# A change to a kernel

A Trainium2 kernel in raw Bass. Each change is traced through the code before it is run; then its result is given, and at the end why.

## The inputs

The reference program's inputs, by name, type and shape:

~~~text
x: float32 [128, 64, 512]
adj: float32 [64, 64]
L0_gnn_bias: float32 [512]
L1_gnn_W_lang: float32 [512, 512]
L1_gnn_W_grav: float32 [512, 512]
L1_gnn_W_V: float32 [512, 512]
L1_gnn_W_O: float32 [512, 512]
L1_gnn_gate_logit: float32 []
L1_gnn_log_sigma: float32 []
~~~

## The kernel

This version passes the check below. Parts that the changes do not touch are left out, as marked.

~~~python
import concourse.bass as bass
from concourse import mybir
from contextlib import ExitStack
def bass_two_layer_graph_resnorm(
    nc: bass.Bass,
    x: bass.AP,
    adj: bass.AP,
    bias: bass.AP,
    w_lang: bass.AP,
    w_grav: bass.AP,
    w_v: bass.AP,
    w_o: bass.AP,
    gate_logit: bass.AP,
    log_sigma: bass.AP,
    out: bass.AP,
):
    fp32 = mybir.dt.float32
    fp32r = mybir.dt.float32r
    ALU = mybir.AluOpType
    ACT = mybir.ActivationFunctionType
    B, N, D = x.shape
    R = 128
    NP = 4
    NG = B * N // (R * NP)
    DC = D // R
    GT = NP * R
    LN_EPS = 1e-5
    EPS = 1e-8
    L, G = 0, 1
    NBLK = DC * (DC + 1) // 2
    ROW_AT = [i * DC - i * (i - 1) // 2 for i in range(DC)]
    PROJ = [(L, 3), (L, 0), (L, 2), (L, 1), (G, 3), (G, 0), (G, 2), (G, 1)] + [("u", p) for p in range(NP)]
    NPROJ = len(PROJ)
    NRING = 3
    NSETUP = 2 * DC + 2 * DC
    assert NG % 2 == 0 and NPROJ % NRING == 0
    def ring_of(k):
        return (NSETUP + k) % NRING
    x_v = x.rearrange("(g p b) n f -> g (b n) p f", p=NP, b=2)
    out_v = out.rearrange("(g p b) n f -> g (b n) p f", p=NP, b=2)
    ctx = ExitStack()
    with ctx:
        def sb(name, shape, dt=fp32):
            return ctx.enter_context(nc.sbuf_tensor(name, shape, dt))
        def pb(name):
            return ctx.enter_context(nc.psum_tensor(name, [R, 512], fp32))
        def sem(name):
            return ctx.enter_context(nc.semaphore(name))
# ... lines 49 to 55 left out
        bias_bc = sb("bias_bc", [R, D])
# ... lines 57 to 64 left out
        M_hi = sb("M_hi", [R, DC, D], fp32r)
        M_lo = sb("M_lo", [R, DC, D], fp32r)
        x_sb = sb("x_sb", [R, NP, D])
        x_hi = sb("x_hi", [R, NP, D], fp32r)
        x_lo = sb("x_lo", [R, NP, D], fp32r)
# ... lines 70 to 74 left out
        u_hi = sb("u_hi", [R, NP, D], fp32r)
        u_lo = sb("u_lo", [R, NP, D], fp32r)
        P_sb = [sb(f"P_sb{q}", [R, 2, 2, R]) for q in range(2)]
# ... lines 78 to 83 left out
        X_g = sb("X_g", [R, 2, R])
        K_l = sb("K_l", [R, 2, R])
        K_sb = sb("K_sb", [R, 2, R])
        KT_hi = sb("KT_hi", [R, 2, R], fp32r)
        KT_lo = sb("KT_lo", [R, 2, R], fp32r)
        sq = [sb(f"sq{q}", [R, 2, 2]) for q in range(2)]
        sq_floor = [sb(f"sq_floor{q}", [R, 2, 2]) for q in range(2)]
        norms = [sb(f"norms{q}", [R, 2, 2]) for q in range(2)]
# ... lines 92 to 112 left out
        def half(view, k):
            return view[:, k * DC * D:(k + 1) * DC * D].rearrange("p (c d) -> p c d", c=DC)
        W_hi = [half(yT_w[0], 0), half(yT_w[0], 1), u_hi[:, :, :], hT_hi[1][:, :, :]]
        W_lo = [half(yT_w[1], 0), half(yT_w[1], 1), u_lo[:, :, :], hT_lo[1][:, :, :]]
        ring = [pb(f"ring{i}") for i in range(NRING)]
        bank_x = pb("bank_x")
# ... lines 119 to 121 left out
        bank_r = pb("bank_r")
        hT_banks = [bank_x, bank_k, bank_pt, bank_r]
        p_ps = bank_p[:, :].rearrange("r (p s c) -> r p s c", p=2, s=2)
        pt_ps = bank_pt[:, :].rearrange("r (p s c) -> r p s c", p=2, s=2)
        row_ps = bank_r[:, :].rearrange("r (s p c) -> r s p c", p=2, s=2)
        kt_ps = bank_pt[:, 0:2 * R].rearrange("r (p c) -> r p c", p=2)
        w_loaded = [sem(f"w_loaded{i}") for i in range(4)]
        adj_zeroed = sem("adj_zeroed")
        adj_loaded = sem("adj_loaded")
        bias_loaded = sem("bias_loaded")
# ... lines 132 to 138 left out
        w_lo_done = sem("w_lo_done")
        setup_done = sem("setup_done")
        setup_hi = sem("setup_hi")
        setup_split = sem("setup_split")
        x0_loaded = [sem(f"x0_loaded{c}") for c in range(2)]
        x_loaded = sem("x_loaded")
        x_hi_done = sem("x_hi_done")
        x_lo_done = sem("x_lo_done")
        l0_done = sem("l0_done")
        y_added = sem("y_added")
# ... lines 149 to 161 left out
        p_copied = sem("p_copied")
# ... lines 163 to 179 left out
        kt_done = sem("kt_done")
        kt_hi_done = sem("kt_hi_done")
        kt_split = sem("kt_split")
# ... lines 183 to 189 left out
        o_ready = sem("o_ready")
        stored = [sem(f"stored{p}") for p in range(NP)]
        block = ctx.enter_context(nc.Block())
        def parts(hi, lo, hi2, lo2):
            return [(hi, hi2), (hi, lo2), (lo, hi2)]
        def settle(engine):
            engine.nop(nofuse=True)
        @block.sync
        def _(sp):
            sp.wait_ge(adj_zeroed, 1)
            for b in range(2):
                s = slice(b * N, (b + 1) * N)
                sp.dma_start(adj_bd[s, s], adj).then_inc(adj_loaded, 16)
            for c in range(2):
                s = slice(2 * c, 2 * c + 2)
                sp.dma_start(x_sb[:, s, :], x_v[0][:, s, :]).then_inc(x0_loaded[c], 16)
            sp.dma_start(w_raw[0][:, :, :], w_lang.rearrange("(c p) d -> p c d", p=R)).then_inc(w_loaded[0], 16)
            sp.dma_start(gates[:, 0:1], gate_logit.partition_broadcast(R)).then_inc(gates_loaded, 16)
            sp.dma_start(gates[:, 1:2], log_sigma.partition_broadcast(R)).then_inc(gates_loaded, 16)
            sp.dma_start(bias_bc[:, :], bias.partition_broadcast(R)).then_inc(bias_loaded, 16)
            for i, w in ((1, w_grav), (2, w_v)):
                sp.dma_start(w_raw[i][:, :, :], w.rearrange("(c p) d -> p c d", p=R)).then_inc(w_loaded[i], 16)
            sp.wait_ge(w_lo_done, DC)
            sp.dma_start(w_raw[0][:, :, :], w_o.rearrange("(c p) d -> p c d", p=R)).then_inc(w_loaded[3], 16)
            sp.wait_ge(x_lo_done, NP)
            sp.dma_start(x_sb[:, :, :], x_v[1]).then_inc(x_loaded, 16)
            def load(g):
                sp.wait_ge(x_lo_done, NP * g)
                sp.dma_start(x_sb[:, :, :], x_v[g]).then_inc(x_loaded, 16)
            def store(g):
                for p in range(NP):
                    sp.wait_ge(o_ready, NP * g + p + 1)
                    sp.dma_start(out_v[g][:, p, :], o_sb[:, p, :]).then_inc(stored[p], 16)
            load(2)
            with sp.Fori(1, NG - 2, 1) as g:
                load(g + 2)
                store(g - 1)
            store(NG - 3)
            store(NG - 2)
            store(NG - 1)
            for p in range(NP):
                sp.wait_ge(stored[p], 16 * NG)
        @block.tensor
        def _(pe):
            def layer0(g, p):
                pe.wait_ge(x_lo_done, NP * g + p + 1)
                if p >= 2:
                    pe.wait_ge(y_added, NP * g + p - 1)
                elif p == 1 and not (isinstance(g, int) and g < 2):
                    pe.wait_ge(p_copied, 2 * g - 2)
                bank = (bank_x, bank_p)[p % 2]
                for n, (w, r) in enumerate(parts(mix_hi, mix_lo, x_hi, x_lo)):
                    last = pe.matmul(bank[:, :], w[:, :], r[:, p, :], start=n == 0, stop=n == 2)
                last.then_inc(l0_done, 1)
            def transpose_h(g, par, p):
                pe.wait_ge(h_ready, NP * g + p + 1)
                if p == 0:
                    pe.wait_ge(y_added, NP * g + 3)
                elif isinstance(g, int) and g < 2:
                    pass
                elif p == 2:
                    pe.wait_ge(kt_split, 2 * g - 2)
                else:
                    pe.wait_ge(z_added, NP * g - NP)
                for c in range(DC):
                    last = pe.transpose(hT_banks[p][:, c * R:(c + 1) * R], h_sb[par][:, p, c * R:(c + 1) * R], ident[:, :])
                last.then_inc(hT_done, 1)
            def project(g, par, k):
                kind, j = PROJ[k]
                if k == 0:
                    pe.wait_ge(hT_split, NP * g + NP)
                if isinstance(g, int) and g == 0 and k < NRING:
                    pe.wait_ge(setup_split, NSETUP - NRING + 1 + k)
                else:
                    pe.wait_ge(proj_split, NPROJ * g + k - NRING + 1)
                bank = ring[ring_of(k)]
                if kind == "u":
                    s = slice(j * R, (j + 1) * R)
                    terms = [(a[:, i, s], b[:, i, :]) for i in range(DC)
                             for a, b in parts(hT_hi[par], hT_lo[par], M_hi, M_lo)]
                else:
                    terms = [(a[:, ROW_AT[i] + j - i, :], b[:, i, :]) for i in range(j + 1)
                             for a, b in parts(T_hi[kind], T_lo[kind], hT_hi[par], hT_lo[par])]
                for n, (a, b) in enumerate(terms):
                    last = pe.matmul(bank[:, :], a, b, start=n == 0, stop=n == len(terms) - 1)
                last.then_inc(proj_done, 1)
            def gram(g, par, q):
                pe.wait_ge(proj_split, NPROJ * g + 2 * DC)
                if q:
                    pe.wait_ge(p_copied, 2 * g + q)
                elif isinstance(g, int) and g == NG - 1:
                    pe.wait_ge(p_copied, 2 * g)
                else:
                    pe.wait_ge(y_added, NP * g + 2 * NP)
                for pp in range(2):
                    s = slice((2 * q + pp) * R, (2 * q + pp + 1) * R)
                    terms = [(a[:, i, s], b[:, i, :, s]) for i in range(DC)
                             for a, b in parts(hT_hi[par], hT_lo[par], yT_hi, yT_lo)]
                    for n, (a, b) in enumerate(terms):
                        last = pe.matmul(p_ps[:, pp, :, :], a, b, start=n == 0, stop=n == len(terms) - 1)
                last.then_inc(gram_done, 1)
            def transpose_p(g, q):
                d = 2 * g + q
                pe.wait_ge(p_copied, d + 1)
                if q:
                    pe.wait_ge(s2_done, d)
                for pp in range(2):
                    for s in (L, G):
                        last = pe.transpose(pt_ps[:, pp, s, :], P_sb[q][:, pp, s, :], ident[:, :])
                last.then_inc(pt_done, 1)
                pe.wait_ge(cols_ready, d + 1)
                if q:
                    pe.wait_ge(x0_done, d)
                for s, col in ((L, norms[q][:, 1, :]), (G, sq[q][:, G, :])):
                    for pp in range(2):
                        last = pe.transpose(row_ps[:, s, pp, :], col[:, pp:pp + 1].to_broadcast([R, R]), ident[:, :])
                last.then_inc(rows_done, 1)
            def transpose_k(g, q):
                pe.wait_ge(k_done, 2 * g + q + 1)
                pe.wait_ge(s2_done, 2 * g + 2)
                if q:
                    pe.wait_ge(kt_split, 2 * g + 1)
                for pp in range(2):
                    last = pe.transpose(kt_ps[:, pp, :], K_sb[:, pp, :], ident[:, :])
                last.then_inc(kt_done, 1)
            def apply_k(g, p):
                pe.wait_ge(kt_split, 2 * g + p // 2 + 1)
                pe.wait_ge(proj_split, NPROJ * g + 2 * DC + p + 1)
                if p == 1:
                    pe.wait_ge(x0_done, 2 * g + 2)
                elif p >= 2:
                    pe.wait_ge(z_added, NP * g + p - 1)
                bank = (bank_k, bank_r)[p % 2]
                for n, (a, b) in enumerate(parts(KT_hi, KT_lo, u_hi, u_lo)):
                    last = pe.matmul(bank[:, :], a[:, p % 2, :], b[:, p, :], start=n == 0, stop=n == 2)
                last.then_inc(ku_done, 1)
            def step(g, par, tail=True):
                project(g, par, 0)
                if tail:
                    transpose_p(g - 1, 0)
                project(g, par, 1)
                project(g, par, 2)
                project(g, par, 3)
                if tail:
                    transpose_p(g - 1, 1)
                project(g, par, 4)
                if tail:
                    transpose_k(g - 1, 0)
                project(g, par, 5)
                project(g, par, 6)
                if tail:
                    apply_k(g - 1, 0)
                    apply_k(g - 1, 1)
                project(g, par, 7)
                if tail:
                    transpose_k(g - 1, 1)
                layer0(g + 1, 0)
                layer0(g + 1, 1)
                project(g, par, 8)
                if tail:
                    apply_k(g - 1, 2)
                    apply_k(g - 1, 3)
                layer0(g + 1, 2)
                layer0(g + 1, 3)
                project(g, par, 9)
                project(g, par, 10)
                gram(g, par, 0)
                transpose_h(g + 1, 1 - par, 0)
                transpose_h(g + 1, 1 - par, 1)
                project(g, par, 11)
                transpose_h(g + 1, 1 - par, 2)
                transpose_h(g + 1, 1 - par, 3)
                gram(g, par, 1)
            at = 0
            def setup(cols, terms, split_before=None):
                nonlocal at
                if at >= NRING:
                    pe.wait_ge(setup_split, at - NRING + 1)
                for n, (a, b) in enumerate(terms):
                    if split_before is not None and n % 3 == 0:
                        pe.wait_ge(w_lo_done, split_before + n // 3 + 1)
                    last = pe.matmul(ring[at % NRING][:, 0:cols], a, b, start=n == 0, stop=n == len(terms) - 1)
                last.then_inc(setup_done, 1)
                at += 1
            pe.wait_ge(mix_steps, 6)
            for s in (L, G):
                layer0(0, 2 * s)
                layer0(0, 2 * s + 1)
                for i in range(DC):
                    setup(D - i * R, [(a[:, e, i * R:(i + 1) * R], b[:, e, i * R:D]) for e in range(DC)
                                      for a, b in parts(W_hi[s], W_lo[s], W_hi[s], W_lo[s])],
                          DC * s if i == 0 else None)
            pe.wait_ge(w_loaded[3], 16)
            for e in range(DC):
                pe.wait_ge(setup_split, at - NRING + 1)
                for f in range(DC):
                    last = pe.transpose(ring[at % NRING][:, f * R:(f + 1) * R],
                                        w_raw[0][:, f, e * R:(e + 1) * R], ident[:, :])
                last.then_inc(setup_done, 1)
                at += 1
                transpose_h(0, 0, e)
            pe.wait_ge(w_lo_done, 3 * DC)
            pe.wait_ge(setup_split, at)
            for i in range(DC):
                setup(D, [(a[:, e, i * R:(i + 1) * R], b[:, e, :]) for e in range(DC)
                          for a, b in parts(W_hi[2], W_lo[2], W_hi[3], W_lo[3])])
            step(0, 0, tail=False)
            step(1, 1)
            with pe.Fori(2, NG - 2, 2) as g:
                step(g, 0)
                step(g + 1, 1)
# ... lines 401 to 407 left out
            transpose_p(g - 1, 1)
            project(g, 1, 4)
            transpose_k(g - 1, 0)
            project(g, 1, 5)
            project(g, 1, 6)
            apply_k(g - 1, 0)
            apply_k(g - 1, 1)
            project(g, 1, 7)
            transpose_k(g - 1, 1)
            project(g, 1, 8)
            gram(g, 1, 0)
            apply_k(g - 1, 2)
            apply_k(g - 1, 3)
            gram(g, 1, 1)
            pe.wait_ge(kt_split, 2 * g)
            pe.wait_ge(z_added, NP * g)
            transpose_p(g, 0)
            project(g, 1, 9)
            project(g, 1, 10)
            transpose_p(g, 1)
            project(g, 1, 11)
            transpose_k(g, 0)
            apply_k(g, 0)
            apply_k(g, 1)
            transpose_k(g, 1)
            apply_k(g, 2)
            apply_k(g, 3)
        def proj_dst(k, which):
            kind, j = PROJ[k]
            if kind == "u":
                return (u_hi, u_lo)[which][:, j, :]
            return (yT_hi, yT_lo)[which][:, j, kind, :]
        @block.scalar
        def _(act):
            def copy(dst, src, scale=1.0):
                return act.activation(dst, src, ACT.Copy, scale=scale)
            def split_x(g, c):
                if isinstance(g, int) and g == 0:
                    act.wait_ge(x0_loaded[c], 16)
                elif c == 0:
                    act.wait_ge(x_loaded, 16 * g)
                    act.wait_ge(l0_done, NP * g)
                s = slice(2 * c, 2 * c + 2)
                copy(x_hi[:, s, :], x_sb[:, s, :]).then_inc(x_hi_done, 1)
            def normalise_h(g, par, p):
                act.wait_ge(y_scale, 2 * g + p // 2 + 1)
                act.activation(h_sb[par][:, p, :], h_sb[par][:, p, :], ACT.Identity, scale=y_rs[:, p:p + 1],
                               bias=y_nb[:, p:p + 1]).then_inc(h_ready, 1)
            def hi_hT(g, par, p):
                act.wait_ge(hT_done, NP * g + p + 1)
                copy(hT_hi[par][:, :, p * R:(p + 1) * R],
                     hT_banks[p][:, :].rearrange("p (c r) -> p c r", c=DC)).then_inc(hT_hi_done, 1)
            def hi_proj(g, k):
                act.wait_ge(proj_done, NPROJ * g + k + 1)
                copy(proj_dst(k, 0), ring[ring_of(k)][:, :]).then_inc(proj_hi, 1)
            def copy_p(g, q):
                act.wait_ge(gram_done, 2 * g + q + 1)
                if not (isinstance(g, int) and g == 0):
                    act.wait_ge(s2_done, 2 * g + q - 1)
                copy(P_sb[q][:, :, :, :], p_ps).then_inc(p_copied, 1)
            def exp_g(g, q):
                act.wait_ge(negd_done, 2 * g + q + 1)
                for pp in range(2):
                    last = act.activation(E_g[:, pp, :], negd[:, pp, :], ACT.Exp, scale=neg_inv[:, 0:1],
                                          bias=exp_bias[q][:, pp:pp + 1])
                last.then_inc(exp_done, 1)
            def scale_l(g, q):
                act.wait_ge(coef_done, 2 * g + q + 1)
                for pp in range(2):
                    last = act.activation(K_l[:, pp, :], X_l[:, pp, :], ACT.Copy, scale=coef[:, pp:pp + 1])
                last.then_inc(kl_done, 1)
            def hi_kt(g, q):
                act.wait_ge(kt_done, 2 * g + q + 1)
                copy(KT_hi[:, :, :], kt_ps).then_inc(kt_hi_done, 1)
            def normalise_out(g, p):
                act.wait_ge(z_scale, 2 * g + p // 2 + 1)
                act.activation(o_sb[:, p, :], o_sb[:, p, :], ACT.Identity, scale=z_rs[:, p:p + 1],
                               bias=z_nb[:, p:p + 1]).then_inc(o_ready, 1)
            def step(g, par, tail=True):
                split_x(g + 1, 0)
# ... lines 488 to 527 left out
            def hi_weight(i):
                act.wait_ge(w_loaded[i], 16)
                for c in range(DC):
                    copy(W_hi[i][:, c, :], w_raw[i][:, c, :]).then_inc(w_hi_done, 1)
            def hi_row(s, i):
                at = DC * s + i
                act.wait_ge(setup_done, at + 1)
                bank = ring[at % NRING]
                last = copy(T_hi[s][:, ROW_AT[i], :], bank[:, 0:R])
                if i < DC - 1:
                    last = copy(T_hi[s][:, ROW_AT[i] + 1:ROW_AT[i] + DC - i, :],
                                bank[:, R:D - i * R].rearrange("p (b c) -> p b c", c=R), scale=2.0)
                last.then_inc(setup_hi, 1)
            act.wait_ge(mix_steps, 4)
            copy(mix_hi[:, :], mix[:, :]).then_inc(mix_steps, 1)
            split_x(0, 0)
            split_x(0, 1)
            hi_weight(0)
            act.wait_ge(gates_loaded, 32)
            act.activation(gate_e[:, 0:1], gates[:, 0:1], ACT.Exp, scale=-1.0)
            act.activation(gate_e[:, 1:2], gates[:, 1:2], ACT.Exp).then_inc(gate_exp, 1)
            hi_weight(1)
            for i in range(DC):
                hi_row(L, i)
            normalise_h(0, 0, 0)
            normalise_h(0, 0, 1)
            hi_weight(2)
            for i in range(DC):
                hi_row(G, i)
            normalise_h(0, 0, 2)
            normalise_h(0, 0, 3)
            for dst in (W_hi[3], M_hi[:, :, :]):
                for i in range(DC):
                    at = (2 if dst is W_hi[3] else 3) * DC + i
                    act.wait_ge(setup_done, at + 1)
                    copy(dst[:, i, :], ring[at % NRING][:, :]).then_inc(setup_hi, 1)
                    if dst is W_hi[3]:
                        hi_hT(0, 0, i)
            step(0, 0, tail=False)
            step(1, 1)
            with act.Fori(2, NG - 2, 2) as g:
                step(g, 0)
                step(g + 1, 1)
# ... lines 571 to 578 left out
            exp_g(g - 1, 1)
            hi_proj(g, 4)
            hi_kt(g - 1, 0)
            scale_l(g - 1, 1)
            hi_proj(g, 5)
            hi_proj(g, 6)
            hi_proj(g, 7)
            hi_kt(g - 1, 1)
            normalise_out(g - 1, 0)
            normalise_out(g - 1, 1)
            copy_p(g, 0)
            hi_proj(g, 8)
            copy_p(g, 1)
            exp_g(g, 0)
            normalise_out(g - 1, 2)
            hi_proj(g, 9)
            scale_l(g, 0)
            normalise_out(g - 1, 3)
            hi_proj(g, 10)
            exp_g(g, 1)
            scale_l(g, 1)
            hi_proj(g, 11)
            hi_kt(g, 0)
            hi_kt(g, 1)
            for p in range(NP):
                normalise_out(g, p)
        @block.vector
        def _(dve):
            def add_y(g, par, q):
                duo = (2 * q, 2 * q + 1)
                for p in duo:
                    dve.wait_ge(l0_done, NP * g + p + 1)
                    dve.tensor_tensor(h_sb[par][:, p, :], (bank_x, bank_p)[p % 2][:, :], bias_bc[:, :],
                                      ALU.add).then_inc(y_added, 1)
                for p in duo:
                    dve.wait_ge(y_added, NP * g + p + 1)
                    dve.bn_stats(y_bn[:, p, :], h_sb[par][:, p, :]).then_inc(y_counted, 1)
                dve.wait_ge(y_counted, NP * g + 2 * q + 2)
                settle(dve)
                for p in duo:
                    last = dve.bn_aggr(y_mv[:, p, :], y_bn[:, p, :])
                last.then_inc(y_stats, 1)
            def lo_hT(g, par, p):
                dve.wait_ge(hT_hi_done, NP * g + p + 1)
                s = slice(p * R, (p + 1) * R)
                dve.tensor_tensor(hT_lo[par][:, :, s], hT_banks[p][:, :].rearrange("p (c r) -> p c r", c=DC),
                                  hT_hi[par][:, :, s], ALU.subtract).then_inc(hT_split, 1)
            def lo_proj(g, k):
                dve.wait_ge(proj_hi, NPROJ * g + k + 1)
                dve.tensor_tensor(proj_dst(k, 1), ring[ring_of(k)][:, :], proj_dst(k, 0),
                                  ALU.subtract).then_inc(proj_split, 1)
            def diagonals(g, q):
                dve.wait_ge(p_copied, 2 * g + q + 1)
                if q:
                    dve.wait_ge(sq_done, 2 * g + q)
                for pp in range(2):
                    for s in (L, G):
                        last = dve.tensor_tensor_reduce(
                            out=diag_scr[:, 2 * pp + s, :], in0=P_sb[q][:, pp, s, :], in1=ident[:, :], scale=1.0,
                            scalar=0.0, op0=ALU.mult, op1=ALU.add, accum_out=sq[q][:, s, pp:pp + 1])
                last.then_inc(sq_done, 1)
            def similarities(g, q):
                d = 2 * g + q
                dve.wait_ge(pt_done, d + 1)
                dve.tensor_tensor(S2[:, :, :, :], pt_ps, P_sb[q][:, :, :, :], ALU.add).then_inc(s2_done, 1)
                dve.wait_ge(rows_done, d + 1)
                dve.wait_ge(s2_done, d + 1)
                dve.scalar_tensor_tensor(negd[:, :, :], S2[:, :, G, :], -1.0, row_ps[:, G, :, :], ALU.mult,
                                         ALU.add).then_inc(negd_done, 1)
                dve.scalar_tensor_tensor(X0[:, :, :], S2[:, :, L, :], 0.0, row_ps[:, L, :, :], ALU.max,
                                         ALU.mult).then_inc(x0_done, 1)
                dve.wait_ge(x0_done, d + 1)
                for pp in range(2):
                    last = dve.tensor_tensor_reduce(
                        out=X_l[:, pp, :], in0=X0[:, pp, :], in1=mask[:, :], scale=1.0, scalar=0.0,
                        op0=ALU.mult, op1=ALU.add, accum_out=sums[:, pp:pp + 1])
                last.then_inc(xl_done, 1)
            def coefficients(g, q):
                d = 2 * g + q
                dve.wait_ge(exp_done, d + 1)
                for pp in range(2):
                    last = dve.scalar_tensor_tensor(X_g[:, pp, :], E_g[:, pp, :], 1.0, mask[:, :], ALU.min, ALU.mult,
                                                    accum_out=sums[:, 2 + pp:3 + pp])
                last.then_inc(xg_done, 1)
                dve.wait_ge(xg_done, d + 1)
                dve.wait_ge(xl_done, d + 1)
                dve.tensor_tensor(dens[:, :], sums[:, :], floors[q][:, :], ALU.max).then_inc(dens_done, 1)
                dve.wait_ge(dens_done, d + 1)
                dve.reciprocal(recs[:, :], dens[:, :]).then_inc(recs_done, 1)
                dve.wait_ge(recs_done, d + 1)
                dve.tensor_tensor(coef[:, :], recs[:, :], mixw[:, :], ALU.mult).then_inc(coef_done, 1)
            def combine(g, q):
                dve.wait_ge(coef_done, 2 * g + q + 1)
                dve.wait_ge(kl_done, 2 * g + q + 1)
                for pp in range(2):
                    last = dve.scalar_tensor_tensor(K_sb[:, pp, :], X_g[:, pp, :], coef[:, 2 + pp:3 + pp],
                                                    K_l[:, pp, :], ALU.mult, ALU.add)
                last.then_inc(k_done, 1)
            def lo_kt(g, q):
                dve.wait_ge(kt_hi_done, 2 * g + q + 1)
                dve.tensor_tensor(KT_lo[:, :, :], kt_ps, KT_hi[:, :, :], ALU.subtract).then_inc(kt_split, 1)
            def add_z(g, par, q):
                duo = (2 * q, 2 * q + 1)
                for p in duo:
                    dve.wait_ge(ku_done, NP * g + p + 1)
                    if not (isinstance(g, int) and g == 0):
                        dve.wait_ge(stored[p], 16 * g)
                    dve.tensor_tensor(o_sb[:, p, :], (bank_k, bank_r)[p % 2][:, :], h_sb[par][:, p, :],
                                      ALU.add).then_inc(z_added, 1)
                for p in duo:
                    dve.wait_ge(z_added, NP * g + p + 1)
                    dve.bn_stats(z_bn[:, p, :], o_sb[:, p, :]).then_inc(z_counted, 1)
                dve.wait_ge(z_counted, NP * g + 2 * q + 2)
                settle(dve)
                for p in duo:
                    last = dve.bn_aggr(z_mv[:, p, :], z_bn[:, p, :])
                last.then_inc(z_stats, 1)
            def step(g, par, tail=True):
                if tail:
                    diagonals(g - 1, 1)
                lo_proj(g, 0)
                if tail:
                    similarities(g - 1, 0)
                lo_proj(g, 1)
                if tail:
                    coefficients(g - 1, 0)
                lo_proj(g, 2)
                if tail:
                    combine(g - 1, 0)
                lo_proj(g, 3)
                if tail:
                    similarities(g - 1, 1)
                    coefficients(g - 1, 1)
                    lo_kt(g - 1, 0)
                lo_proj(g, 4)
                if tail:
                    combine(g - 1, 1)
                lo_proj(g, 5)
                lo_proj(g, 6)
                if tail:
                    add_z(g - 1, 1 - par, 0)
                lo_proj(g, 7)
                if tail:
                    lo_kt(g - 1, 1)
                add_y(g + 1, 1 - par, 0)
                lo_proj(g, 8)
                if tail:
                    add_z(g - 1, 1 - par, 1)
                add_y(g + 1, 1 - par, 1)
                lo_proj(g, 9)
                lo_proj(g, 10)
                diagonals(g, 0)
                lo_hT(g + 1, 1 - par, 0)
                lo_hT(g + 1, 1 - par, 1)
                lo_proj(g, 11)
                lo_hT(g + 1, 1 - par, 2)
                lo_hT(g + 1, 1 - par, 3)
# ... lines 736 to 742 left out
            dve.wait_ge(mix_steps, 5)
            dve.tensor_tensor(mix_lo[:, :], mix[:, :], mix_hi[:, :], ALU.subtract).then_inc(mix_steps, 1)
            def lo_weight(i):
                for c in range(DC):
                    dve.wait_ge(w_hi_done, DC * i + c + 1)
                    dve.tensor_tensor(W_lo[i][:, c, :], w_raw[i][:, c, :], W_hi[i][:, c, :],
                                      ALU.subtract).then_inc(w_lo_done, 1)
            def lo_row(s, i):
                at = DC * s + i
                dve.wait_ge(setup_hi, at + 1)
                bank = ring[at % NRING]
                first = ROW_AT[i]
                last = dve.tensor_tensor(T_lo[s][:, first, :], bank[:, 0:R], T_hi[s][:, first, :], ALU.subtract)
                if i < DC - 1:
                    b = slice(first + 1, first + DC - i)
                    last = dve.scalar_tensor_tensor(
                        T_lo[s][:, b, :], bank[:, R:D - i * R].rearrange("p (b c) -> p b c", c=R), 2.0,
                        T_hi[s][:, b, :], ALU.mult, ALU.subtract)
                last.then_inc(setup_split, 1)
            lo_weight(0)
            dve.wait_ge(bias_loaded, 16)
            add_y(0, 0, 0)
            lo_weight(1)
            for i in range(DC):
# ... lines 767 to 780 left out
            lo_weight(2)
            for i in range(DC):
                lo_row(G, i)
            for hi, lo in ((W_hi[3], W_lo[3]), (M_hi[:, :, :], M_lo[:, :, :])):
                for i in range(DC):
                    at = (2 if hi is W_hi[3] else 3) * DC + i
                    dve.wait_ge(setup_hi, at + 1)
                    dve.tensor_tensor(lo[:, i, :], ring[at % NRING][:, :], hi[:, i, :],
                                      ALU.subtract).then_inc(setup_split, 1)
                    if hi is W_hi[3]:
                        lo_hT(0, 0, i)
            step(0, 0, tail=False)
            step(1, 1)
            with dve.Fori(2, NG - 2, 2) as g:
                step(g, 0)
                step(g + 1, 1)
# ... lines 797 to 808 left out
            lo_kt(g - 1, 0)
            lo_proj(g, 4)
            combine(g - 1, 1)
            lo_proj(g, 5)
            lo_proj(g, 6)
            add_z(g - 1, 0, 0)
            lo_proj(g, 7)
            lo_kt(g - 1, 1)
            diagonals(g, 0)
            add_z(g - 1, 0, 1)
            lo_proj(g, 8)
            similarities(g, 0)
            diagonals(g, 1)
            coefficients(g, 0)
            lo_proj(g, 9)
            combine(g, 0)
            lo_proj(g, 10)
            similarities(g, 1)
            coefficients(g, 1)
            lo_proj(g, 11)
            lo_kt(g, 0)
            combine(g, 1)
            add_z(g, 1, 0)
            lo_kt(g, 1)
            add_z(g, 1, 1)
        @block.gpsimd
        def _(pool):
            def split_x(g, p):
                pool.wait_ge(x_hi_done, 2 * g + p // 2 + 1)
                pool.tensor_tensor(x_lo[:, p, :], x_sb[:, p, :], x_hi[:, p, :], ALU.subtract).then_inc(x_lo_done, 1)
            def scale_of(stats, ve_done, rs_done, scale, mv, ve, nm, rs, nb, d, q):
                pq = slice(2 * q, 2 * q + 2)
                pool.wait_ge(stats, d + 1)
                settle(pool)
                pool.tensor_scalar(ve[:, pq], mv[:, pq, 1], LN_EPS, None, ALU.add).then_inc(ve_done, 1)
                pool.wait_ge(ve_done, d + 1)
                pool.tensor_tensor(rs[:, pq], ve[:, pq], pow_half[:, 2:4], ALU.pow).then_inc(rs_done, 1)
                pool.tensor_scalar(nm[:, pq], mv[:, pq, 0], -1.0, None, ALU.mult).then_inc(rs_done, 1)
                pool.wait_ge(rs_done, 2 * d + 2)
                pool.tensor_tensor(nb[:, pq], nm[:, pq], rs[:, pq], ALU.mult).then_inc(scale, 1)
            def scale_y(g, q):
                scale_of(y_stats, y_ve_done, y_rs_done, y_scale, y_mv, y_ve, y_nm, y_rs, y_nb, 2 * g + q, q)
            def scale_z(g, q):
                scale_of(z_stats, z_ve_done, z_rs_done, z_scale, z_mv, z_ve, z_nm, z_rs, z_nb, 2 * g + q, q)
            def columns(g, q):
# ... lines 854 to 864 left out
                settle(pool)
                pool.tensor_scalar(floors[q][:, 0:2], norms[q][:, 0, :], 2 * EPS, None, ALU.mult).then_inc(cols_ready, 1)
            def step(g, tail=True):
                if tail:
                    columns(g - 1, 1)
                for p in range(NP):
                    split_x(g + 1, p)
                for q in range(2):
                    if tail:
                        scale_z(g - 1, q)
                    scale_y(g + 1, q)
                columns(g, 0)
# ... lines 877 to 883 left out
            pool.memset(floors[0][:, 2:4], EPS)
            pool.memset(floors[1][:, 2:4], EPS).then_inc(pow_ready, 1)
            pool.wait_ge(pow_ready, 1)
            for p in range(NP):
                split_x(0, p)
            for q in range(2):
                scale_y(0, q)
            pool.wait_ge(gate_steps, 3)
# ... lines 892 to 904 left out
_INS = ['x', 'adj', 'L0_gnn_bias', 'L1_gnn_W_lang', 'L1_gnn_W_grav', 'L1_gnn_W_V', 'L1_gnn_W_O', 'L1_gnn_gate_logit',
        'L1_gnn_log_sigma']
_OUTS = [((128, 64, 512), 'float32')]
def kernel(**inputs):
# ... lines 909 to 914 left out
    for name in _INS:
        a = _np.ascontiguousarray(inputs[name])
        arrays[f"in_{name}_dram"] = a
        args.append(nc.dram_tensor(f"in_{name}_dram", a.shape, _mybir.dt.from_np(a.dtype), kind="ExternalInput").ap())
    for i, (shape, dtype) in enumerate(_OUTS):
        dt = _mybir.dt.from_np(_np.dtype(dtype))
        args.append(nc.dram_tensor(f"out_{i}_dram", shape, dt, kind="ExternalOutput").ap())
# ... lines 922 to 926 left out
~~~

## The check

Each version is built for the chip and then run in the instruction-level simulator with its race detector on. The run must end, and the outputs must be finite and agree with the reference within bounds. A version can fail by a data race, a semaphore race, a deadlock, NaN or inf, wrong values, a read of memory that it has not written, or a refusal by the build. The simulator fills memory that was never written with NaN and refuses most reads of bytes that still belong to an earlier tile.

## Change 1, to the kernel above

~~~diff
--- before.py
+++ after.py
@@ -122,6 +122,7 @@
         bank_r = pb("bank_r")
         hT_banks = [bank_x, bank_k, bank_pt, bank_r]
         p_ps = bank_p[:, :].rearrange("r (p s c) -> r p s c", p=2, s=2)
+        last_p_ps = bank_x[:, :].rearrange("r (p s c) -> r p s c", p=2, s=2)
         pt_ps = bank_pt[:, :].rearrange("r (p s c) -> r p s c", p=2, s=2)
         row_ps = bank_r[:, :].rearrange("r (s p c) -> r s p c", p=2, s=2)
         kt_ps = bank_pt[:, 0:2 * R].rearrange("r (p c) -> r p c", p=2)
@@ -142,6 +143,7 @@
         setup_split = sem("setup_split")
         x0_loaded = [sem(f"x0_loaded{c}") for c in range(2)]
         x_loaded = sem("x_loaded")
+        x0_hi_done = sem("x0_hi_done")
         x_hi_done = sem("x_hi_done")
         x_lo_done = sem("x_lo_done")
         l0_done = sem("l0_done")
@@ -190,23 +192,24 @@
         o_ready = sem("o_ready")
         stored = [sem(f"stored{p}") for p in range(NP)]
         block = ctx.enter_context(nc.Block())
+        def p_bank(g, q):
+            return last_p_ps if isinstance(g, int) and g == NG - 1 and q else p_ps
         def parts(hi, lo, hi2, lo2):
             return [(hi, hi2), (hi, lo2), (lo, hi2)]
         def settle(engine):
             engine.nop(nofuse=True)
         @block.sync
         def _(sp):
+            sp.dma_start(x_sb[:, 0:2, :], x_v[0][:, 0:2, :]).then_inc(x0_loaded[0], 16)
             sp.wait_ge(adj_zeroed, 1)
             for b in range(2):
                 s = slice(b * N, (b + 1) * N)
                 sp.dma_start(adj_bd[s, s], adj).then_inc(adj_loaded, 16)
-            for c in range(2):
-                s = slice(2 * c, 2 * c + 2)
-                sp.dma_start(x_sb[:, s, :], x_v[0][:, s, :]).then_inc(x0_loaded[c], 16)
             sp.dma_start(w_raw[0][:, :, :], w_lang.rearrange("(c p) d -> p c d", p=R)).then_inc(w_loaded[0], 16)
+            sp.dma_start(bias_bc[:, :], bias.partition_broadcast(R)).then_inc(bias_loaded, 16)
+            sp.dma_start(x_sb[:, 2:4, :], x_v[0][:, 2:4, :]).then_inc(x0_loaded[1], 16)
             sp.dma_start(gates[:, 0:1], gate_logit.partition_broadcast(R)).then_inc(gates_loaded, 16)
             sp.dma_start(gates[:, 1:2], log_sigma.partition_broadcast(R)).then_inc(gates_loaded, 16)
-            sp.dma_start(bias_bc[:, :], bias.partition_broadcast(R)).then_inc(bias_loaded, 16)
             for i, w in ((1, w_grav), (2, w_v)):
                 sp.dma_start(w_raw[i][:, :, :], w.rearrange("(c p) d -> p c d", p=R)).then_inc(w_loaded[i], 16)
             sp.wait_ge(w_lo_done, DC)
@@ -275,10 +278,11 @@
                 last.then_inc(proj_done, 1)
             def gram(g, par, q):
                 pe.wait_ge(proj_split, NPROJ * g + 2 * DC)
-                if q:
+                if isinstance(g, int) and g == NG - 1:
+                    if not q:
+                        pe.wait_ge(p_copied, 2 * g)
+                elif q:
                     pe.wait_ge(p_copied, 2 * g + q)
-                elif isinstance(g, int) and g == NG - 1:
-                    pe.wait_ge(p_copied, 2 * g)
                 else:
                     pe.wait_ge(y_added, NP * g + 2 * NP)
                 for pp in range(2):
@@ -286,7 +290,7 @@
                     terms = [(a[:, i, s], b[:, i, :, s]) for i in range(DC)
                              for a, b in parts(hT_hi[par], hT_lo[par], yT_hi, yT_lo)]
                     for n, (a, b) in enumerate(terms):
-                        last = pe.matmul(p_ps[:, pp, :, :], a, b, start=n == 0, stop=n == len(terms) - 1)
+                        last = pe.matmul(p_bank(g, q)[:, pp, :, :], a, b, start=n == 0, stop=n == len(terms) - 1)
                 last.then_inc(gram_done, 1)
             def transpose_p(g, q):
                 d = 2 * g + q
@@ -361,13 +365,13 @@
                 transpose_h(g + 1, 1 - par, 3)
                 gram(g, par, 1)
             at = 0
-            def setup(cols, terms, split_before=None):
+            def setup(cols, terms, split_by=None, split_before=0):
                 nonlocal at
                 if at >= NRING:
                     pe.wait_ge(setup_split, at - NRING + 1)
                 for n, (a, b) in enumerate(terms):
-                    if split_before is not None and n % 3 == 0:
-                        pe.wait_ge(w_lo_done, split_before + n // 3 + 1)
+                    if split_by is not None and n % 3 == 0:
+                        pe.wait_ge(split_by, split_before + n // 3 + 1)
                     last = pe.matmul(ring[at % NRING][:, 0:cols], a, b, start=n == 0, stop=n == len(terms) - 1)
                 last.then_inc(setup_done, 1)
                 at += 1
@@ -378,21 +382,24 @@
                 for i in range(DC):
                     setup(D - i * R, [(a[:, e, i * R:(i + 1) * R], b[:, e, i * R:D]) for e in range(DC)
                                       for a, b in parts(W_hi[s], W_lo[s], W_hi[s], W_lo[s])],
-                          DC * s if i == 0 else None)
+                          w_lo_done if i == 0 else None, DC * s)
             pe.wait_ge(w_loaded[3], 16)
             for e in range(DC):
+                if e == NRING:
+                    transpose_h(0, 0, 0)
                 pe.wait_ge(setup_split, at - NRING + 1)
                 for f in range(DC):
                     last = pe.transpose(ring[at % NRING][:, f * R:(f + 1) * R],
                                         w_raw[0][:, f, e * R:(e + 1) * R], ident[:, :])
                 last.then_inc(setup_done, 1)
                 at += 1
-                transpose_h(0, 0, e)
+            for p in range(1, NP):
+                transpose_h(0, 0, p)
             pe.wait_ge(w_lo_done, 3 * DC)
-            pe.wait_ge(setup_split, at)
             for i in range(DC):
                 setup(D, [(a[:, e, i * R:(i + 1) * R], b[:, e, :]) for e in range(DC)
-                          for a, b in parts(W_hi[2], W_lo[2], W_hi[3], W_lo[3])])
+                          for a, b in parts(W_hi[2], W_lo[2], W_hi[3], W_lo[3])],
+                      setup_split if i == 0 else None, 2 * DC)
             step(0, 0, tail=False)
             step(1, 1)
             with pe.Fori(2, NG - 2, 2) as g:
@@ -411,25 +418,25 @@
             project(g, 1, 5)
             project(g, 1, 6)
             apply_k(g - 1, 0)
+            transpose_k(g - 1, 1)
             apply_k(g - 1, 1)
             project(g, 1, 7)
-            transpose_k(g - 1, 1)
-            project(g, 1, 8)
-            gram(g, 1, 0)
             apply_k(g - 1, 2)
             apply_k(g - 1, 3)
+            gram(g, 1, 0)
             gram(g, 1, 1)
             pe.wait_ge(kt_split, 2 * g)
             pe.wait_ge(z_added, NP * g)
             transpose_p(g, 0)
+            project(g, 1, 8)
+            transpose_p(g, 1)
             project(g, 1, 9)
+            transpose_k(g, 0)
             project(g, 1, 10)
-            transpose_p(g, 1)
-            project(g, 1, 11)
-            transpose_k(g, 0)
             apply_k(g, 0)
             apply_k(g, 1)
             transpose_k(g, 1)
+            project(g, 1, 11)
             apply_k(g, 2)
             apply_k(g, 3)
         def proj_dst(k, which):
@@ -442,13 +449,15 @@
             def copy(dst, src, scale=1.0):
                 return act.activation(dst, src, ACT.Copy, scale=scale)
             def split_x(g, c):
-                if isinstance(g, int) and g == 0:
-                    act.wait_ge(x0_loaded[c], 16)
-                elif c == 0:
+                if c == 0:
                     act.wait_ge(x_loaded, 16 * g)
                     act.wait_ge(l0_done, NP * g)
                 s = slice(2 * c, 2 * c + 2)
                 copy(x_hi[:, s, :], x_sb[:, s, :]).then_inc(x_hi_done, 1)
+            def split_x0(c):
+                act.wait_ge(x0_loaded[c], 16)
+                for p in (2 * c, 2 * c + 1):
+                    copy(x_hi[:, p, :], x_sb[:, p, :]).then_inc(x0_hi_done, 1)
             def normalise_h(g, par, p):
                 act.wait_ge(y_scale, 2 * g + p // 2 + 1)
                 act.activation(h_sb[par][:, p, :], h_sb[par][:, p, :], ACT.Identity, scale=y_rs[:, p:p + 1],
@@ -464,7 +473,7 @@
                 act.wait_ge(gram_done, 2 * g + q + 1)
                 if not (isinstance(g, int) and g == 0):
                     act.wait_ge(s2_done, 2 * g + q - 1)
-                copy(P_sb[q][:, :, :, :], p_ps).then_inc(p_copied, 1)
+                copy(P_sb[q][:, :, :, :], p_bank(g, q)).then_inc(p_copied, 1)
             def exp_g(g, q):
                 act.wait_ge(negd_done, 2 * g + q + 1)
                 for pp in range(2):
@@ -540,9 +549,9 @@
                 last.then_inc(setup_hi, 1)
             act.wait_ge(mix_steps, 4)
             copy(mix_hi[:, :], mix[:, :]).then_inc(mix_steps, 1)
-            split_x(0, 0)
-            split_x(0, 1)
+            split_x0(0)
             hi_weight(0)
+            split_x0(1)
             act.wait_ge(gates_loaded, 32)
             act.activation(gate_e[:, 0:1], gates[:, 0:1], ACT.Exp, scale=-1.0)
             act.activation(gate_e[:, 1:2], gates[:, 1:2], ACT.Exp).then_inc(gate_exp, 1)
@@ -554,15 +563,16 @@
             hi_weight(2)
             for i in range(DC):
                 hi_row(G, i)
-            normalise_h(0, 0, 2)
-            normalise_h(0, 0, 3)
-            for dst in (W_hi[3], M_hi[:, :, :]):
+                if i in (1, 2):
+                    normalise_h(0, 0, i + 1)
+            def hi_value(dst, at):
                 for i in range(DC):
-                    at = (2 if dst is W_hi[3] else 3) * DC + i
-                    act.wait_ge(setup_done, at + 1)
-                    copy(dst[:, i, :], ring[at % NRING][:, :]).then_inc(setup_hi, 1)
-                    if dst is W_hi[3]:
-                        hi_hT(0, 0, i)
+                    act.wait_ge(setup_done, at + i + 1)
+                    copy(dst[:, i, :], ring[(at + i) % NRING][:, :]).then_inc(setup_hi, 1)
+            hi_value(W_hi[3], 2 * DC)
+            for p in range(NP):
+                hi_hT(0, 0, p)
+            hi_value(M_hi, 3 * DC)
             step(0, 0, tail=False)
             step(1, 1)
             with act.Fori(2, NG - 2, 2) as g:
@@ -582,24 +592,24 @@
             scale_l(g - 1, 1)
             hi_proj(g, 5)
             hi_proj(g, 6)
+            hi_kt(g - 1, 1)
             hi_proj(g, 7)
-            hi_kt(g - 1, 1)
+            copy_p(g, 0)
             normalise_out(g - 1, 0)
+            copy_p(g, 1)
             normalise_out(g - 1, 1)
-            copy_p(g, 0)
+            normalise_out(g - 1, 2)
+            exp_g(g, 0)
             hi_proj(g, 8)
-            copy_p(g, 1)
-            exp_g(g, 0)
-            normalise_out(g - 1, 2)
-            hi_proj(g, 9)
             scale_l(g, 0)
             normalise_out(g - 1, 3)
-            hi_proj(g, 10)
+            hi_proj(g, 9)
+            hi_kt(g, 0)
             exp_g(g, 1)
             scale_l(g, 1)
+            hi_proj(g, 10)
+            hi_kt(g, 1)
             hi_proj(g, 11)
-            hi_kt(g, 0)
-            hi_kt(g, 1)
             for p in range(NP):
                 normalise_out(g, p)
         @block.vector
@@ -685,6 +695,8 @@
                         dve.wait_ge(stored[p], 16 * g)
                     dve.tensor_tensor(o_sb[:, p, :], (bank_k, bank_r)[p % 2][:, :], h_sb[par][:, p, :],
                                       ALU.add).then_inc(z_added, 1)
+            def count_z(g, q):
+                duo = (2 * q, 2 * q + 1)
                 for p in duo:
                     dve.wait_ge(z_added, NP * g + p + 1)
                     dve.bn_stats(z_bn[:, p, :], o_sb[:, p, :]).then_inc(z_counted, 1)
@@ -717,6 +729,7 @@
                 lo_proj(g, 6)
                 if tail:
                     add_z(g - 1, 1 - par, 0)
+                    count_z(g - 1, 0)
                 lo_proj(g, 7)
                 if tail:
                     lo_kt(g - 1, 1)
@@ -724,6 +737,7 @@
                 lo_proj(g, 8)
                 if tail:
                     add_z(g - 1, 1 - par, 1)
+                    count_z(g - 1, 1)
                 add_y(g + 1, 1 - par, 1)
                 lo_proj(g, 9)
                 lo_proj(g, 10)
@@ -759,7 +773,13 @@
                         T_lo[s][:, b, :], bank[:, R:D - i * R].rearrange("p (b c) -> p b c", c=R), 2.0,
                         T_hi[s][:, b, :], ALU.mult, ALU.subtract)
                 last.then_inc(setup_split, 1)
+            def split_x0(c):
+                for p in (2 * c, 2 * c + 1):
+                    dve.wait_ge(x0_hi_done, p + 1)
+                    dve.tensor_tensor(x_lo[:, p, :], x_sb[:, p, :], x_hi[:, p, :], ALU.subtract).then_inc(x_lo_done, 1)
+            split_x0(0)
             lo_weight(0)
+            split_x0(1)
             dve.wait_ge(bias_loaded, 16)
             add_y(0, 0, 0)
             lo_weight(1)
@@ -781,14 +801,15 @@
             lo_weight(2)
             for i in range(DC):
                 lo_row(G, i)
-            for hi, lo in ((W_hi[3], W_lo[3]), (M_hi[:, :, :], M_lo[:, :, :])):
+            def lo_value(hi, lo, at):
                 for i in range(DC):
-                    at = (2 if hi is W_hi[3] else 3) * DC + i
-                    dve.wait_ge(setup_hi, at + 1)
-                    dve.tensor_tensor(lo[:, i, :], ring[at % NRING][:, :], hi[:, i, :],
+                    dve.wait_ge(setup_hi, at + i + 1)
+                    dve.tensor_tensor(lo[:, i, :], ring[(at + i) % NRING][:, :], hi[:, i, :],
                                       ALU.subtract).then_inc(setup_split, 1)
-                    if hi is W_hi[3]:
-                        lo_hT(0, 0, i)
+            lo_value(W_hi[3], W_lo[3], 2 * DC)
+            for p in range(NP):
+                lo_hT(0, 0, p)
+            lo_value(M_hi, M_lo, 3 * DC)
             step(0, 0, tail=False)
             step(1, 1)
             with dve.Fori(2, NG - 2, 2) as g:
@@ -811,30 +832,34 @@
             combine(g - 1, 1)
             lo_proj(g, 5)
             lo_proj(g, 6)
+            lo_kt(g - 1, 1)
             add_z(g - 1, 0, 0)
             lo_proj(g, 7)
-            lo_kt(g - 1, 1)
+            add_z(g - 1, 0, 1)
+            count_z(g - 1, 0)
             diagonals(g, 0)
-            add_z(g - 1, 0, 1)
+            count_z(g - 1, 1)
+            diagonals(g, 1)
+            similarities(g, 0)
+            coefficients(g, 0)
             lo_proj(g, 8)
-            similarities(g, 0)
-            diagonals(g, 1)
-            coefficients(g, 0)
+            combine(g, 0)
+            similarities(g, 1)
             lo_proj(g, 9)
-            combine(g, 0)
+            lo_kt(g, 0)
+            coefficients(g, 1)
+            combine(g, 1)
             lo_proj(g, 10)
-            similarities(g, 1)
-            coefficients(g, 1)
-            lo_proj(g, 11)
-            lo_kt(g, 0)
-            combine(g, 1)
             add_z(g, 1, 0)
             lo_kt(g, 1)
+            count_z(g, 0)
+            lo_proj(g, 11)
             add_z(g, 1, 1)
+            count_z(g, 1)
         @block.gpsimd
         def _(pool):
             def split_x(g, p):
-                pool.wait_ge(x_hi_done, 2 * g + p // 2 + 1)
+                pool.wait_ge(x_hi_done, 2 * g + p // 2 - 1)
                 pool.tensor_tensor(x_lo[:, p, :], x_sb[:, p, :], x_hi[:, p, :], ALU.subtract).then_inc(x_lo_done, 1)
             def scale_of(stats, ve_done, rs_done, scale, mv, ve, nm, rs, nb, d, q):
                 pq = slice(2 * q, 2 * q + 2)
@@ -884,8 +909,6 @@
             pool.memset(floors[0][:, 2:4], EPS)
             pool.memset(floors[1][:, 2:4], EPS).then_inc(pow_ready, 1)
             pool.wait_ge(pow_ready, 1)
-            for p in range(NP):
-                split_x(0, p)
             for q in range(2):
                 scale_y(0, q)
             pool.wait_ge(gate_steps, 3)
~~~

### Trace

1. The hunks in order, with NG = 16, DC = 4, NSETUP = 16.
 - Adds `last_p_ps`, a view of bank_x; adds sem `x0_hi_done`; adds `p_bank`, which picks bank_x only for gram(15,1).
 - SP: first x half issued first, bias and second x half reordered.
 - `gram`: waits change for g = 15, destination through `p_bank`.
 - `setup`: takes a semaphore. W_O transposes are regrouped with transpose_h(0,0,·), and `wait_ge(setup_split, at)` goes.
 - PE tail (g = 15): transpose_k(14,1), the apply_k calls, the grams and projects 8 to 11 are reordered.
 - ACT: `split_x0`, `copy_p` through `p_bank`, `hi_value`, normalise_h moves, tail reordered.
 - DVE: `count_z` split from `add_z`, `split_x0`, `lo_value`, tail reordered.
 - Pool: x_hi_done threshold lowered by 2, its split_x(0,·) removed.

2. Startup x split. ACT writes x_hi page p and increments x0_hi_done; DVE waits p+1, writes x_lo and increments x_lo_done to 4. PE's layer0(0,p) waits x_lo_done p+1. Each half waits its own x0_loaded of 16, so the early DMA is covered. No consumer reads x_hi earlier.

3. Does x_lo_done with two incrementing engines race? Pool's first increment needs x_hi_done >= 2·1+0-1 = 1, from ACT split_x(1,0). That waits l0_done 4, hence layer0(0,3), hence x_lo_done 4. All DVE increments come first. For g = 1, p = 2 the threshold is 2, met by the second ACT copy. For g = 15 the thresholds are 29 and 30, again matching two per group after group 0. Closed by `act.wait_ge(l0_done, NP * g)`.

4. Setup ring. W_O transposes use at = 8..11. At e = 3, at = 11, PE waits setup_split 9, which lo_value i = 0 supplies after setup_hi 9 and setup_done 9. transpose_h(0,0,0) just before needs h_ready 1 and y_added 3. ACT issues normalise_h(0,0,0) before the G rows; the DVE lines with the second add_y are left out, so nothing is claimed of them. The M product at = 12 waits setup_split 10, then 9, 10, 11, 12 before terms 0, 3, 6, 9, so every W_lo[3] slice is present before use. W_hi[3] is written before each matching lo. Rows 1 to 3 follow on PE after those waits. The removed `wait_ge(setup_split, at)` is replaced.

5. Could that order deadlock? ACT does four W copies (setup_done 9..12), then four hT copies (hT_done 1..4), then M (setup_done 13..16). PE produces 9..11, hT 1, 12, hT 2..4, 13..16. PE reaches 12 with only setup_split 9. DVE follows the same sequence. No cycle.

6. New use of bank_x. Its last earlier tenant is transpose_h(15,1,0), read by hi_hT and lo_hT. project(15,0) waits hT_split 64, so gram(15,1) comes after both reads. No layer0(16) exists in the tail. copy_p(15,1) waits gram_done 32. P_sb[1] is rewritten after s2_done 30, meaning the DVE has added group 14's second pair. gram(15,0) into bank_p waits p_copied 30. The bank switch is sound.

7. Moved transpose_k(14,1) in the PE tail. The new order is
`apply_k(g - 1, 0)`, `transpose_k(g - 1, 1)`, `apply_k(g - 1, 1)`, `project(g, 1, 7)`.
KT_hi and KT_lo are single buffers of [R, 2, R], holding one pair q at a time. apply_k(14,1) uses `a[:, p % 2, :]`, column block 1, and must see the q = 0 contents, as its wait is kt_split >= 2·14+0+1 = 29. Who may overwrite them?

8. transpose_k(14,1) waits k_done 30, s2_done 30 and kt_split 29, writes kt_ps in bank_pt and raises kt_done to 30. ACT hi_kt(14,1) waits only `act.wait_ge(kt_done, 2 * g + q + 1)` = 30, then writes `KT_hi[:, :, :]`, both blocks. Its predecessor on ACT is hi_proj(15,6), which waits proj_done 187. project(15,6) precedes apply_k(14,0) on PE and so proves nothing about apply_k(14,1).

9. Does any wait hold PE or ACT apart? apply_k(14,1) waits kt_split 29, proj_split 12·14+10 = 178 and x0_done 30. All were met before transpose_k(14,1) could run, since k_done 30 follows combine(14,1), itself after similarities(14,1). So on completion of the transpose, ACT may begin writing KT_hi while PE starts three matmuls reading KT_hi and KT_lo. No ku_done wait stands in hi_kt or lo_kt. The Trainium skill's big-picture page says engines run in parallel and synchronize only through semaphores. PE program order puts the read after the transpose, never before ACT's write.

10. The same for KT_lo: DVE lo_kt(14,1) waits kt_hi_done 30 and writes KT_lo, now placed ahead of `add_z(g - 1, 0, 0)`, whose ku_done waits would previously have held it. So the DVE write is also unordered with apply_k(14,1)'s reads. In the old text transpose_k(14,1) followed apply_k(14,1), and kt_done 30 implied the reads had finished. The later group-15 part keeps apply_k(15,0), apply_k(15,1), transpose_k(15,1), which is in order.

11. Remaining tail for a stall. DVE has lo_kt(14,1) before add_z; PE supplies kt_done before ku_done for p = 1, consistent. For g = 15, project 8 follows transpose_p(15,0); similarities(15,0), exp and coefficients precede lo_proj 8 without needing project 9. transpose_k(15,0) after project 9 needs combine(15,0), ahead of lo_proj 9. transpose_k(15,1) needs combine(15,1), ahead of lo_proj 10, and project 11 needs only proj_split 189. add_z(15,1,0) waits ku_done 62, issued before project 11. No cycle shows in the printed lines; Pool's columns and the omitted tail lines remain unseen.

12. Weighing. Startup, bank_x and semaphore thresholds hold. The KT_hi overwrite by hi_kt(14,1) against the matmul reads of apply_k(14,1) has no ordering edge on any schedule, and KT_lo has the same gap. Wrong values could follow for tile 1 of group 14, but the detector should meet the unordered accesses first. The expected result is a data race report in the tail.

Verdict before the run: it fails with a data race (chance of passing: 4 in 100).

### Result

The version failed with a data race.

~~~text
RaceCondition: Single-core race (core 0)
WRITE(KT_hi) without proper synchronization with prior op READ(KT_hi) which is PE instruction #3475, but this WRITE is only synchronized with PE instructions through #3473.
Prior Instruction I-1914 :  PE Matmult out=[dt.float32@bank_r_set:[[512, 128], [1, 512]]] in=[dt.float32r@u_lo_set+512:[[2048, 128], [1, 512]], dt.float32r@KT_hi_set+128:[[256, 128], [1, 128]]] start_tensor_calc=False stop_tensor_calc=False tile_size=(128, 128) tile_position=(0, 0) 
Current Instruction I-2666 : ACT Activation wait:S[kt_done]>=30 out=[dt.float32r@KT_hi_set:[[256, 128], [1, 256]]] in=[dt.float32@bank_pt_set:[[512, 128], [1, 256]], 0, 1, 0] func=ActivationFunctionType.Copy  update:S[kt_hi_done]++1
~~~

## Trying a fix

Steps 7 to 9 found it: the message's write is `hi_kt(14, 1)`, released by `kt_done` 30; its PE read #3475 of `KT_hi` is in `apply_k(14, 1)`, beyond #3473. Issuing `transpose_k(g - 1, 1)` after that call orders both `KT_hi` and `KT_lo`.

~~~diff
--- before.py
+++ after.py
@@ -419,6 +419,6 @@
             project(g, 1, 6)
             apply_k(g - 1, 0)
+            apply_k(g - 1, 1)
             transpose_k(g - 1, 1)
-            apply_k(g - 1, 1)
             project(g, 1, 7)
             apply_k(g - 1, 2)
~~~

Now `kt_done` 30 follows the reads of `apply_k(14, 1)`, and `lo_kt` inherits that order through `kt_hi_done`. Both PE calls still precede `project(g, 1, 7)`, so ACT's `hi_kt` before `hi_proj` 7 and the vector engine's `lo_kt` before `add_z` are fed without a cycle. Counts and memory are unchanged. Group 15 already has this order; the left-out Pool and tail lines are the remaining risk of a hidden fault. Chance of passing: 91 in 100.

The patched version passed the check.

The run confirms that, with the two calls swapped, the race is gone and no second fault that the check catches was hidden behind it; the patched version was not run on a chip. The patch cures the fault in `KT_hi` and, by the same edge, the unreported gap in `KT_lo`. It gives up the change's early issue of `transpose_k(14, 1)` ahead of `apply_k(14, 1)`. The printed lines show another place to mend: `hi_kt(14, 1)` could wait for `ku_done` 58, which `apply_k(14, 1)` raises; that was not run.

## Why change 1 failed

The rule comes from the code and the message: a single buffer may be rewritten only after its last reader is ordered before the writer. Before the change, PE's program order, which put the reading matmuls ahead of the transpose, protected `hi_kt` and `lo_kt`. A chip is exposed too: engines synchronize only through semaphores, so tile 1 could be multiplied by the wrong K. How often is not run.

The trace in hindsight. Steps 7 to 9 decided it. The recounts hold: proj_done 187, proj_split 178, kt_split 29, x_hi_done 29 and 30, ku_done 62.

The KT_lo write in step 10 is real in the code but not named by the message; the patched version orders it through the same swap. Steps 4 and 11 left unseen lines open. The failing run ended at the race, so it does not settle them, but the patched version kept the startup order and the rest of the tail and passed.

To carry over. When an instruction whose semaphore releases another engine's refill of a single buffer is moved ahead of a read of that buffer, list the buffer's readers and check that the waits before the refill still imply they finished.
